# A change to a kernel

A Trainium2 kernel in raw Bass. Each change is traced through the code before it is run; then its result is given, and at the end why.

## The inputs

The reference program's inputs, by name, type and shape:

~~~text
x: float32 [16, 64, 256]
ctx_2048: float32 [16, 64, 256]
mask_BxS2_bk0: bool [16, 64]
g_xattn: float32 [2]
g_ffn: float32 [2]
L0_xattn_w: float32 [256]
L0_xattn_u: float32 [256]
L0_ffn_w_gate_up: float32 [2048, 256]
L0_ffn_w_proj: float32 [256, 1024]
L1_ffn_weight: float32 [256, 256]
L1_ffn_weight_scale: float32 []
L1_ffn_bias: float32 [256]
~~~

## The kernel

This version passes the check below. Parts that the changes do not touch are left out, as marked.

~~~python
from contextlib import ExitStack
import concourse.bass as bass
from concourse import mybir
from concourse.alu_op_type import AluOpType as ALU
ACT = mybir.ActivationFunctionType
AX_X = mybir.AxisListType.X
F32 = mybir.dt.float32
BF16 = mybir.dt.bfloat16
FP16 = mybir.dt.float16
U16 = mybir.dt.uint16
U8 = mybir.dt.uint8
P = 128
LN_EPS = 1e-5
RMS_EPS = 2.0 ** -23
GROUP = 64
SCALE_MIN = 1e-8
WARM_UP = 32
WARM_FFN = 8
WARM_TAIL = 8
WARM_LAST = 10
WEIGHT_CAP = 2.0 ** 59
FP8_MAX = 448.0
# ... lines 23 to 25 left out
MASKED = 1e30
def gated_blocks(nc, x, ctx_in, mask, g_xattn, g_ffn, w_decay, u_bonus, w_gate_up, w_proj,
                 w_lin, w_lin_scale, b_lin, out):
    B, T, C = x.shape
    H = w_proj.shape[1]
    NTOK = B * T
    TILES = NTOK // P
    CHUNKS = 2
    TPC = TILES // CHUNKS
    CT = TPC * P
    BPC = B // CHUNKS
    CH = C // P
    HT = H // P
    RG = 4
    PAIRS = 6
    PARTS = [(0, TPC, 2), (TPC, TPC // 2, 4), (TPC + TPC // 2, TPC // 2, 6)]
    GU_PAIRS = 4
    assert (C, T, H, CT) == (256, 64, 1024, 512)
    with ExitStack() as ctx:
        def sb(name, shape, dt=F32):
            return ctx.enter_context(nc.sbuf_tensor(name, shape, dt))
        def sem(name):
            return ctx.enter_context(nc.semaphore(name))
        ps = ctx.enter_context(nc.psum_tensor("ps", [P, 8, 512], F32))
        xs = sb("xs", [P, TILES, C])
# ... lines 51 to 61 left out
        ident = sb("ident", [P, P])
        group_ones = sb("group_ones", [P, P], BF16)
        group_pick = sb("group_pick", [P, 2], BF16)
        ones_col = sb("ones_col", [P, 1])
        minus_half = sb("minus_half", [P, TPC])
        t_row = sb("t_row", [1, CT], BF16)
        w_row = sb("w_row", [1, C])
        ngrow = sb("ngrow", [1, C])
        ngres = sb("ngres", [1, C])
        ngres2 = sb("ngres2", [1, C])
        ngparts = sb("ngparts", [1, 3, C], BF16)
        wcol = sb("wcol", [P, CH])
        ucol = sb("ucol", [P, CH])
        guard = sb("guard", [P, CH])
        decay_in = sb("decay_in", [P, CH])
        decay = sb("decay", [P, CH])
        bonus = sb("bonus", [P, CH])
        gates = sb("gates", [P, 4])
        tg = sb("tg", [P, 4])
        dec = sb("dec", [P, CH, CT])
        GR = sb("GR", [P, 2, CHUNKS * CH, BPC, T])
        Gs, R = GR[:, 0, :, :, :], GR[:, 1, :, :, :]
        GV = sb("GV", [P, CHUNKS * CH, BPC, T])
        SV = sb("SV", [P, CHUNKS * CH, CT])
# ... lines 86 to 98 left out
        pexp = sb("pexp", [P, 1])
        pscale = sb("pscale", [P, 1])
        rms_eps = sb("rms_eps", [P, 1])
        sil = sb("sil", [P, 2, CT])
        hbuf = sb("hbuf", [P, 2, CT])
        sq = sb("sq", [P, 2, CT])
        sqsum = sb("sqsum", [P, CHUNKS, CT])
        msq = sb("msq", [P, CHUNKS, TPC])
        rinv = sb("rinv", [P, CHUNKS, TPC])
        rcoef = sb("rcoef", [P, CHUNKS, TPC])
        mask_u8 = sb("mask_u8", [P, TILES, T], U8)
        mask_f = sb("mask_f", [P, TILES, T])
        mask_add = sb("mask_add", [P, TILES, T])
        valid = sb("valid", [P, TILES])
        sc = sb("sc", [P, TILES, T])
        scs = sb("scs", [P, TILES, T])
        smax = sb("smax", [P, TILES])
        ssum = sb("ssum", [P, TILES])
        sinv = sb("sinv", [P, TILES])
        scoef = sb("scoef", [P, TILES])
        E = sb("E", [P, TILES, P])
        bias_bc = sb("bias_bc", [P, C])
        bias_g = sb("bias_g", [P, C])
        wls = sb("wls", [P, 1])
        wls_tg = sb("wls_tg", [P, 1])
        wl = sb("wl", [P, CH, C])
        wl_parts = sb("wl_parts", [P, 3, CH, C], BF16)
        amax = sb("amax", [P, len(PARTS)])
        amax1 = sb("amax1", [P, 1])
# ... lines 128 to 133 left out
        ET = wp_raw[:, 0, :]
# ... lines 135 to 138 left out
        squares = [sq[:, 0, :], sq[:, 1, :], S1[:, 1, :], S1[:, 3, :]]
        num = GV
        y = SV
        xn3T = den.rearrange("p (a b) t -> p a (b t)", a=CH)
        xq = wabs[:, 0:2, :]
        res = xs
        in_x = [sem("in_x0"), sem("in_x1")]
        in_ctx = [sem("in_ctx0"), sem("in_ctx1")]
        in_wgu = [sem(f"in_wgu{i}") for i in range(RG)]
        in_wp = sem("in_wp")
        in_wlin = sem("in_wlin")
        in_cols = sem("in_cols")
        in_gates = sem("in_gates")
        in_wls = sem("in_wls")
        in_mask = sem("in_mask")
        in_bias = sem("in_bias")
        ident_0 = sem("ident_0")
        ident_ready = sem("ident_ready")
        const_ready = sem("const_ready")
        group_0 = sem("group_0")
        group_ready = sem("group_ready")
        edges_ready = sem("edges_ready")
# ... lines 161 to 164 left out
        tg_ready = sem("tg_ready")
# ... lines 166 to 233 left out
        bias_ready = sem("bias_ready")
# ... lines 235 to 244 left out
        x_t = x.rearrange("b t c -> (b t) c").rearrange("(i p) c -> p i c", p=P)
        ctx_t = ctx_in.rearrange("b t c -> (b t) c").rearrange("(i p) c -> p i c", p=P)
        out_t = out.rearrange("b t c -> (b t) c").rearrange("(i p) c -> p i c", p=P)
        wgu_t = w_gate_up.rearrange("(g r p) c -> g p r c", g=RG, p=P)
        wp_t = w_proj.rearrange("(d p) h -> p d h", p=P)
        wlin_t = w_lin.rearrange("(o p) i -> p o i", p=P)
        mask_t = mask.rearrange("(i two) m -> two i m", two=2)
        ROW_GROUPS = [0, 2, 1, 3]
        def act_scales(p):
            return p + 1 if p == 0 else p
        LAST_ORDER = (0, 1, 3, 2)
        def by_half(a):
            return a.rearrange("p (c t) -> p c t", c=CH)
        def xqt_block(k):
            return by_half(xqt[:, k, :])
        def xqm_block(k):
            return by_half(xqm[:, k, :])
        def xq_block(k):
            return xq[:, :, 2 * k * P:2 * (k + 1) * P]
        block = ctx.enter_context(nc.Block())
        @block.sync
        def _(sp):
            for h in range(CHUNKS):
                sp.dma_start(xs[:, h * TPC:(h + 1) * TPC, :], x_t[:, h * TPC:(h + 1) * TPC, :]).then_inc(in_x[h], 16)
                if h == 0:
                    sp.dma_start(w_row[:, :], w_decay.rearrange("(a c) -> a c", a=1)).then_inc(in_cols, 16)
                    with nc.allow_non_contiguous_dma(reason="256 channel values onto the partitions"):
                        sp.dma_start(wcol[:, :], w_decay.rearrange("(c p) -> p c", p=P)).then_inc(in_cols, 16)
                        sp.dma_start(ucol[:, :], u_bonus.rearrange("(c p) -> p c", p=P)).then_inc(in_cols, 16)
                sp.dma_start(ctx_sb[:, h * TPC:(h + 1) * TPC, :], ctx_t[:, h * TPC:(h + 1) * TPC, :]).then_inc(in_ctx[h], 16)
                g = ROW_GROUPS[h]
                sp.dma_start(wgu_raw[:, g, :, :], wgu_t[g]).then_inc(in_wgu[g], 16)
            for g in ROW_GROUPS[2:]:
                sp.dma_start(wgu_raw[:, g, :, :], wgu_t[g]).then_inc(in_wgu[g], 16)
            sp.dma_start(wp_raw[:, :, :], wp_t).then_inc(in_wp, 16)
            sp.dma_start(wlin_raw[:, :, :], wlin_t).then_inc(in_wlin, 16)
            sp.dma_start(bias_bc[:, :], b_lin.partition_broadcast(P)).then_inc(in_bias, 16)
            for s in range(2):
                sp.dma_start(mask_u8[64 * s:64 * s + 64, :, :], mask_t[s].partition_broadcast(64)).then_inc(in_mask, 16)
            for k in range(4):
                sp.wait_ge(fin_ready, k + 1)
                sp.dma_start(out_t[:, 2 * k:2 * k + 2, :], res[:, 2 * k:2 * k + 2, :]).then_inc(out_done, 16)
            sp.wait_ge(out_done, 64)
        @block.gpsimd
        def _(pool):
            own = [0]
            def link(ins):
                own[0] += 1
                ins.then_inc(own_p, 1)
                pool.wait_ge(own_p, own[0])
            pool.memset(ident[:, :], 0.0).then_inc(ident_0, 1)
            pool.wait_ge(ident_0, 1)
            pool.affine_select(out=ident[:, :], in_=ident[:, :], compare_op=ALU.not_equal, fill=1.0, base=0,
                               pattern=[[-1, P]], channel_multiplier=1).then_inc(ident_ready, 1)
            pool.memset(minus_half[:, :], -0.5)
            pool.iota(t_row[:, :], pattern=[[0, BPC], [1, T]], base=0, channel_multiplier=0,
                      allow_small_or_imprecise_dtypes=True)
            pool.memset(ones_col[:, :], 1.0).then_inc(const_ready, 1)
            pool.memset(Gs[:, :, :, 0:1], 0.0)
            pool.memset(GV[:, :, :, 0:1], 0.0)
            pool.memset(R[:, :, :, 0:1], 1.0).then_inc(edges_ready, 1)
            pool.memset(dec[:, :, :], 1.0).then_inc(dec_0, 1)
            pool.wait_ge(dec_0, 1)
            pool.memset(dec.rearrange("p c (b t) -> p c b t", t=T)[:, :, :, 0:1], 0.0).then_inc(dec_0, 1)
            def power_and_shift(stage, first, n, count):
                tiles = slice(first, first + n)
                pool.wait_ge(mv_ready[stage], count)
                link(pool.tensor_scalar(ve[:, stage, tiles], mv[:, stage, tiles, 1], LN_EPS, 1.0, ALU.add, ALU.mult))
                link(pool.tensor_tensor(rstd[:, stage, tiles], ve[:, stage, tiles], minus_half[:, 0:n], ALU.pow))
                link(pool.tensor_scalar(nmean[:, tiles], mv[:, stage, tiles, 0], -1.0, 0.0, ALU.mult, ALU.add))
                pool.tensor_tensor(shift[:, tiles], nmean[:, tiles], rstd[:, stage, tiles],
                                   ALU.mult).then_inc(rstd_ready[stage], 1)
            def power(stage, first, n, count):
                tiles = slice(first, first + n)
                pool.wait_ge(mv_ready[stage], count)
                link(pool.tensor_scalar(ve[:, stage, tiles], mv[:, stage, tiles, 1], LN_EPS, 1.0, ALU.add, ALU.mult))
                pool.tensor_tensor(rstd[:, stage, tiles], ve[:, stage, tiles], minus_half[:, 0:n],
                                   ALU.pow).then_inc(rstd_ready[stage], 1)
            def wkv_products(k):
                h, c = k // CH, k % CH
                v = ctxT[:, c, h * CT:(h + 1) * CT].rearrange("p (b t) -> p b t", t=T)
                pool.wait_ge(ctxT_ready, k + 1)
                pool.wait_ge(G_ready, k + 1)
                pool.tensor_tensor(GV[:, k, :, 1:T], Gs[:, k, :, 1:T], v[:, :, 0:T - 1], ALU.mult).then_inc(GV_ready, 1)
            def wkv_out(k):
                pool.wait_ge(Rv_ready, k + 1)
                pool.tensor_tensor(num[:, k, :, :], num[:, k, :, :], SV[:, k, :].rearrange("p (b t) -> p b t", t=T),
                                   ALU.add).then_inc(num_ready, 1)
                pool.wait_ge(num_ready, k + 1)
                pool.wait_ge(inv_ready, k + 1)
                pool.tensor_tensor(y[:, k, :], num[:, k, :, :].rearrange("p b t -> p (b t)"), den[:, k, :],
                                   ALU.mult).then_inc(y_ready, 1)
# ... lines 337 to 339 left out
            for c in range(CH):
                pool.tensor_scalar(dec[:, c, :], dec[:, c, :], decay[:, c:c + 1], 0.0, ALU.mult,
                                   ALU.add).then_inc(dec_ready, 1)
            pool.memset(E[:, :, :], 0.0)
            power(0, TPC, TPC, 2)
            wkv_products(0)
            wkv_products(1)
            wkv_out(0)
            wkv_out(1)
            wkv_products(2)
            wkv_products(3)
            pool.wait_ge(in_mask, 32)
            link(pool.tensor_scalar(mask_f[:, :, :], mask_u8[:, :, :], 1.0, 0.0, ALU.mult, ALU.add))
            pool.tensor_scalar(mask_add[:, :, :], mask_f[:, :, :], -1.0, MASKED, ALU.add, ALU.mult).then_inc(const_ready, 1)
            power_and_shift(1, 0, TPC, 1)
            pool.wait_ge(in_wls, 16)
            pool.wait_ge(tg_ready, 1)
            pool.tensor_tensor(wls_tg[:, :], wls[:, :], tg[:, 3:4], ALU.mult).then_inc(wls_ready, 1)
            pool.wait_ge(gmax_ready, 1)
            pool.partition_all_reduce(gmax_all[:, :], gmax[:, :], P, bass.bass_isa.ReduceOp.max).then_inc(gmax_done, 1)
            pool.wait_ge(in_bias, 16)
            pool.tensor_scalar(bias_g[:, :], bias_bc[:, :], tg[:, 3:4], 0.0, ALU.mult, ALU.add).then_inc(bias_ready, 1)
            def weight_part(n):
                if n == 0:
                    pool.wait_ge(wl_f, 1)
                    ins = pool.tensor_scalar(wl_parts[:, 0, :, :], wl[:, :, :], 1.0, 0.0, ALU.mult, ALU.add)
                elif n == 1:
                    ins = pool.tensor_tensor(wl_res[:, 0, :, :], wl[:, :, :], wl_parts[:, 0, :, :], ALU.subtract)
                elif n == 2:
                    ins = pool.tensor_scalar(wl_parts[:, 1, :, :], wl_res[:, 0, :, :], 1.0, 0.0, ALU.mult, ALU.add)
                else:
                    ins = pool.tensor_tensor(wl_parts[:, 2, :, :], wl_res[:, 0, :, :], wl_parts[:, 1, :, :], ALU.subtract)
                ins.then_inc(wl_ready, 1)
            def sum_squares(h):
                for j in range(HT):
                    pool.wait_ge(sq_ready, h * HT + j + 1)
                    if j == 0:
                        pool.tensor_scalar(sqsum[:, h, :], squares[0], 1.0, 0.0, ALU.mult, ALU.add).then_inc(sqsum_ready, 1)
                    else:
                        pool.wait_ge(sqsum_ready, h * HT + j)
                        pool.tensor_tensor(sqsum[:, h, :], sqsum[:, h, :], squares[j % 4], ALU.add).then_inc(sqsum_ready, 1)
                    if h == 0 and j == 1:
                        wkv_out(2)
# ... lines 383 to 393 left out
            def rms_power(h):
                pool.wait_ge(msq_ready, h + 1)
                pool.tensor_tensor(rinv[:, h, :], msq[:, h, :], minus_half[:, :], ALU.pow).then_inc(rinv_ready, 1)
            def part_power(stage, q):
                power(stage, PARTS[q][0], PARTS[q][1], q + 1)
# ... lines 399 to 406 left out
            pool.wait_ge(amax_ready, 1)
            pool.partition_all_reduce(amax_all[:, :], amax1[:, :], P, bass.bass_isa.ReduceOp.max).then_inc(amax_done, 1)
            pool.wait_ge(xqf_ready, 1)
            pool.wait_ge(xqm_ready, 1)
            pool.tensor_tensor(xqt_block(3), xqt_block(3), xqm_block(3), ALU.add).then_inc(xqs_ready, 1)
            pool.wait_ge(xqs_ready, 1)
            pool.tensor_tensor(xq_block(3), xqt_block(3), xqm_block(3), ALU.subtract).then_inc(xq_ready[1], 1)
        @block.scalar
        def _(act):
            act.dma_start(gates[:, 0:2], g_xattn.partition_broadcast(P)).then_inc(in_gates, 16)
            act.dma_start(gates[:, 2:4], g_ffn.partition_broadcast(P)).then_inc(in_gates, 16)
            act.dma_start(wls[:, :], w_lin_scale.partition_broadcast(P)).then_inc(in_wls, 16)
            act.wait_ge(in_gates, 32)
            act.activation(tg[:, :], gates[:, :], ACT.Tanh).then_inc(tg_ready, 1)
            act.preload_act_table_set("natural_log_exp_and_others")
            act.wait_ge(cols_ready, 1)
            act.activation(decay[:, :], decay_in[:, :], ACT.Exp).then_inc(decay_exp, 1)
            def front_values(h):
                for c in range(CH):
                    act.wait_ge(vT_ready, CH * h + c + 1)
                    act.activation(ctxT[:, c, h * CT:(h + 1) * CT], ps[:, 2 + c, :], ACT.Copy).then_inc(ctxT_ready, 1)
            def front_keys(h):
                if h == 0:
                    act.wait_ge(edges_ready, 1)
                for c in range(CH):
                    k = CH * h + c
                    kps = ps[:, c, :].rearrange("p (b t) -> p b t", t=T)
                    act.wait_ge(kT_ready, k + 1)
                    act.activation(Gs[:, k, :, 1:T], kps[:, :, 0:T - 1], ACT.Exp).then_inc(G_ready, 1)
                    act.activation(R[:, k, :, 1:T], kps[:, :, 1:T], ACT.Exp, bias=bonus[:, c:c + 1]).then_inc(R_ready, 1)
            def invert(k):
                act.wait_ge(den_ready, k + 1)
                act.activation(den[:, k, :], den[:, k, :], ACT.Ln).then_inc(ln_den, 1)
                act.wait_ge(ln_den, k + 1)
                act.activation(den[:, k, :], den[:, k, :], ACT.Exp, scale=-1.0).then_inc(inv_ready, 1)
            def ln_apply(stage, first, n, count):
                act.wait_ge(rstd_ready[stage], count)
                for i in range(first, first + n):
                    ins = act.activation(xn[:, i, :], res[:, i, :], ACT.Identity, scale=rstd[:, stage, i:i + 1],
                                         bias=shift[:, i:i + 1])
                ins.then_inc(xn_ready_act, 1)
            def weights_in(p):
                act.wait_ge(wT_ps, p + 1)
                act.activation(wT[:, p, :], ps[:, 4:6, :].rearrange("p a b -> p (a b)"), ACT.Copy).then_inc(wT_ready, 1)
            def scales_in(p):
                act.wait_ge(wsum_ps, p + 1)
                act.activation(wscale[:, p, :], ps[:, 6:8, :].rearrange("p a b -> p (a b)"), ACT.Copy,
                               scale=1.0 / GROUP).then_inc(wsc_raw, 1)
            def xn_high(h):
                for c in range(CH):
                    act.wait_ge(xnT_ps, CH * h + c + 1)
                    act.activation(xhi[:, h, c, :], ps[:, 2 + c, :], ACT.Copy).then_inc(xhi_ready, 1)
# ... lines 459 to 480 left out
            def ffn_front(n):
                b = n % 2
                act.wait_ge(gate_ps, n + 1)
                if n >= 2:
                    act.wait_ge(h_ready, n - 1)
                act.activation(sil[:, b, :], ps[:, 4 + 2 * b, :], ACT.Silu).then_inc(sil_ready, 1)
            def ffn_back(n):
                h, j, b = n // HT, n % HT, n % 2
                act.wait_ge(h_ready, n + 1)
                act.activation(hhi[:, h, j, :], hbuf[:, b, :], ACT.Copy).then_inc(hhi_ready, 1)
                if n >= 4:
                    act.wait_ge(sqsum_ready, n - 3)
                act.activation(squares[n % 4], hbuf[:, b, :], ACT.Square).then_inc(sq_ready, 1)
            def columns(q):
                first, n, bank = PARTS[q]
                return slice(first * P, (first + n) * P), n * P, bank
            def linear_weight():
                act.wait_ge(wlT_ps, 1)
                act.wait_ge(wls_ready, 1)
                act.activation(wl[:, :, :].rearrange("p c o -> p (c o)"), ps[:, 3, :], ACT.Copy,
                               scale=wls_tg[:, 0:1]).then_inc(wl_f, 1)
            def q_in(q):
                cols, n, bank = columns(q)
                for c in range(CH):
                    act.wait_ge(qT_ps, CH * q + c + 1)
                    act.activation(qT[:, c, cols], ps[:, bank + c, 0:n], ACT.Copy).then_inc(qT_ready, 1)
# ... lines 507 to 520 left out
            def softmax_exp(h):
                act.wait_ge(scs_ready, h + 1)
                for s in range(2):
                    r = slice(64 * s, 64 * s + 64)
                    act.activation(E[r, h * TPC:(h + 1) * TPC, 64 * s:64 * s + 64], scs[r, h * TPC:(h + 1) * TPC, :],
                                   ACT.Exp).then_inc(E_ready, 1)
            def attn_in(q):
                cols, n, bank = columns(q)
                act.wait_ge(ET_ps, q + 1)
                act.activation(ET[:, cols], ps[:, bank + 1, 0:n], ACT.Copy).then_inc(ET_ready, 1)
            def xn3_in(q):
                cols, n, bank = columns(q)
                for c in range(CH):
                    act.wait_ge(xn3T_ps, CH * q + c + 1)
                    act.activation(xn3T[:, c, cols], ps[:, bank + c, 0:n], ACT.Copy).then_inc(xn3T_ready, 1)
# ... lines 536 to 548 left out
            def over_scale(out, k, done):
                act.activation(out, xn3T[:, :, 2 * k * P:2 * (k + 1) * P], ACT.Copy,
                               scale=finv[:, 0:1]).then_inc(done, 1)
            for n, k in enumerate(LAST_ORDER):
                over_scale(by_half(xqe[:, k, :]), k, xqb_ready)
                if k == 3:
                    over_scale(xqt_block(3), 3, xqf_ready)
            for k in range(4):
                act.wait_ge(lin_ps, k + 1)
                act.activation(res[:, 2 * k:2 * k + 2, :].rearrange("p i c -> p (i c)"), ps[:, k, :], ACT.Copy).then_inc(fin_ready, 1)
        @block.tensor
        def _(pe):
            def front_values(h):
                pe.wait_ge(in_ctx[h], 16)
                for c in range(CH):
                    if h > 0:
                        pe.wait_ge(ctxT_ready, CH * (h - 1) + c + 1)
                    for i in range(TPC):
                        t = pe.transpose(ps[:, 2 + c, i * P:(i + 1) * P],
                                         ctx_sb[:, h * TPC + i, c * P:(c + 1) * P], ident[:, :])
                    t.then_inc(vT_ready, 1)
            def front_keys(h):
                pe.wait_ge(xn_ready[0], h + 1)
                if h == 0:
                    pe.wait_ge(guard_rows, 5)
                    pe.wait_ge(const_ready, 1)
                for c in range(CH):
                    if h > 0:
                        pe.wait_ge(R_ready, CH * (h - 1) + c + 1)
                    for i in range(TPC):
                        pe.matmul(ps[:, c, i * P:(i + 1) * P], xn[:, h * TPC + i, c * P:(c + 1) * P], ident[:, :],
                                  start=(i == 0), stop=False, skip_group_check=True)
                    for part in range(3):
                        mm = pe.matmul(ps[:, c, :], ngparts[0:1, part, c * P:(c + 1) * P], t_row[0:1, :],
                                       start=False, stop=(part == 2), skip_group_check=True)
                    mm.then_inc(kT_ready, 1)
            def weight_transposes(p):
                if p < GU_PAIRS:
                    g = ROW_GROUPS[p]
                    pe.wait_ge(in_wgu[g], 16)
                else:
                    pe.wait_ge(in_wp, 16)
                if p > 0:
                    pe.wait_ge(wT_ready, p)
                for a in range(2):
                    for i in range(4):
                        if p < GU_PAIRS:
                            src = wgu_raw[:, g, i, a * P:(a + 1) * P]
                        else:
                            ht = 4 * (p - GU_PAIRS) + 2 * a + i // 2
                            src = wp_raw[:, i % 2, ht * P:(ht + 1) * P]
                        t = pe.transpose(ps[:, 4 + a, i * P:(i + 1) * P], src, ident[:, :])
                t.then_inc(wT_ps, 1)
            def weight_sums(p):
                pe.wait_ge(wabs_ready, p + 1)
                if p == 2:
                    pe.wait_ge(wsc_ready, 2)
                elif p > 0:
                    pe.wait_ge(wsc_raw, act_scales(p - 1))
                for a in range(2):
                    mm = pe.matmul(ps[:, 6 + a, :], group_ones[:, :], wabs[:, p, a * 512:(a + 1) * 512],
                                   start=True, stop=True)
                mm.then_inc(wsum_ps, 1)
            def scale_picks():
                pe.wait_ge(wsc_ready, GU_PAIRS)
                pe.wait_ge(wT_ready, PAIRS)
                for p in range(GU_PAIRS):
                    for q in range(8):
                        n = 2 * (8 * (2 * (p % 2) + p // 2) + q)
                        mm = pe.matmul(ps[:, 5, n:n + 2], wscale[:, p, q * P:(q + 1) * P], group_pick[:, :],
                                       start=True, stop=True)
                mm.then_inc(gmax_ps, 1)
            def y_back(h):
                bank = 2
# ... lines 623 to 686 left out
            def square_sums(h):
                bank = (2, 4)[h]
                pe.wait_ge(sqsum_ready, HT * (h + 1))
                for i in range(TPC):
                    mm = pe.matmul(ps[:, bank, i:i + 1], sqsum[:, h, i * P:(i + 1) * P], ones_col[:, :],
                                   start=True, stop=True)
                mm.then_inc(msq_ps, 1)
# ... lines 694 to 704 left out
            def probs_back(q):
                first, n, bank = PARTS[q]
                pe.wait_ge(E_ready, 2 if q == 0 else 4)
                for i in range(n):
                    t = pe.transpose(ps[:, bank + 1, i * P:(i + 1) * P], E[:, first + i, :], ident[:, :])
                t.then_inc(ET_ps, 1)
            def attend(q):
                first, n, bank = PARTS[q]
                pe.wait_ge(sc_read, 1 if q == 0 else 2)
                pe.wait_ge(ET_ready, q + 1)
                for i in range(n):
                    o = (i % 2) * C
                    mm = pe.matmul(ps[:, bank + i // 2, o:o + C], ET[:, (first + i) * P:(first + i + 1) * P],
                                   ctx_sb[:, first + i, :], start=True, stop=True)
                mm.then_inc(att_ps, 1)
            def linear_weight():
                pe.wait_ge(in_wlin, 16)
                for c in range(CH):
                    for o in range(2):
                        t = pe.transpose(ps[:, 3, c * C + o * P:c * C + (o + 1) * P],
                                         wlin_raw[:, o, c * P:(c + 1) * P], ident[:, :])
                t.then_inc(wlT_ps, 1)
            def residual_back(k):
                for i in range(2):
                    pe.matmul(ps[:, k, i * C:(i + 1) * C], ident[:, :], bias_g[:, :], start=(i == 0), stop=False,
                              skip_group_check=True)
                for i in range(2):
                    pe.matmul(ps[:, k, i * C:(i + 1) * C], ident[:, :], res[:, 2 * k + i, :], start=False, stop=False,
                              skip_group_check=True)
            def keep_warm(n, bank, data):
                for _ in range(n):
                    pe.matmul(ps[:, bank, :], group_ones[:, :], data[:, 0, 0:512], start=True, stop=True)
            pe.wait_ge(ident_ready, 1)
            for _ in range(WARM_UP):
                pe.transpose(ps[:, 7, 0:P], ident[:, :], ident[:, :])
            front_values(0)
            weight_transposes(0)
            front_keys(0)
            pe.wait_ge(group_ready, 1)
            weight_transposes(1)
            weight_sums(0)
            front_values(1)
# ... lines 747 to 828 left out
            for k in range(4):
                pe.wait_ge(xq_ready[k == 3], 1 if k == 3 else k + 1)
                for i in range(2):
                    n = 2 * k + i
                    for c in range(CH):
                        for part in range(3):
                            mm = pe.matmul(ps[:, k, i * C:(i + 1) * C], xq[:, c, n * P:(n + 1) * P],
                                           wl_parts[:, part, c, :], start=False, stop=(c == CH - 1 and part == 2),
                                           skip_group_check=True)
                mm.then_inc(lin_ps, 1)
        @block.vector
        def _(dve):
            own = [0]
            def step(ins):
                own[0] += 1
                ins.then_inc(own_v, 1)
                return own[0]
            def after(count):
                dve.wait_ge(own_v, count)
            flat = "p b t -> p (b t)"
            def ln_stats(stage, first, n):
                last = None
                for i in range(first, first + n):
                    now = step(dve.bn_stats(stats[:, i, :], res[:, i, :]))
                    if i > first:
                        after(last)
                        step(dve.bn_aggr(mv[:, stage, i - 1, :], stats[:, i - 1, :]))
                    last = now
                after(last)
                dve.bn_aggr(mv[:, stage, first + n - 1, :], stats[:, first + n - 1, :]).then_inc(mv_ready[stage], 1)
            def ln_apply(stage, first, n, count):
                dve.wait_ge(mv_ready[stage], count)
                dve.wait_ge(rstd_ready[stage], count)
                for i in range(first, first + n):
                    ins = dve.tensor_scalar(xn[:, i, :], res[:, i, :], mv[:, stage, i, 0:1], rstd[:, stage, i:i + 1],
                                            ALU.subtract, ALU.mult)
                ins.then_inc(xn_ready[stage], 1)
            def wkv_weights(k):
                c = k % CH
                dve.wait_ge(G_ready, k + 1)
                if k < CH:
                    dve.wait_ge(dec_ready, c + 1)
                return step(dve.tensor_tensor_scan(S1[:, k, :], dec[:, c, :], Gs[:, k, :, :].rearrange(flat), 0.0,
                                                   ALU.mult, ALU.add))
            def wkv_denominator(k, s1):
                after(s1)
                dve.wait_ge(R_ready, k + 1)
                dve.scalar_tensor_tensor(out=den[:, k, :], in0=R[:, k, :, :].rearrange(flat), scalar=WEIGHT_CAP,
                                         in1=S1[:, k, :], op0=ALU.min, op1=ALU.add).then_inc(den_ready, 1)
# ... lines 878 to 887 left out
            def wkv(k):
                wkv_denominator(k, wkv_weights(k))
                wkv_values(k)
            def residual(stage, first, n, bank, coef, count):
                for i in range(n):
                    o = (i % 2) * C
                    ins = dve.scalar_tensor_tensor(out=res[:, first + i, :], in0=ps[:, bank + i // 2, o:o + C],
                                                   scalar=coef(first + i), in1=res[:, first + i, :],
                                                   op0=ALU.mult, op1=ALU.add)
                ins.then_inc(res_ready[stage], 1)
                dve.wait_ge(res_ready[stage], count)
            def mix_out(h):
                dve.wait_ge(tg_ready, 1)
                dve.wait_ge(yT_ready, 2 * h + 2)
                residual(1, h * TPC, TPC, 2, lambda i: tg[:, 0:1], h + 1)
            def weights_abs(p):
                dve.wait_ge(wT_ready, p + 1)
                dve.tensor_scalar(wabs[:, p, :].bitcast(U16), wT[:, p, :].bitcast(U16), 0x7FFF, None,
                                  ALU.bitwise_and).then_inc(wabs_ready, 1)
            def weights_clip(p):
                dve.wait_ge(wsc_raw, act_scales(p))
                dve.tensor_scalar(wscale[:, p, :], wscale[:, p, :], SCALE_MIN, None, ALU.max).then_inc(wsc_ready, 1)
            def weights_scale(p):
                dve.wait_ge(wsum_ps, p + 1)
                dve.tensor_scalar(wscale[:, p, :], ps[:, 6:8, :].rearrange("p a b -> p (a b)"), 1.0 / GROUP, SCALE_MIN,
                                  ALU.mult, ALU.max).then_inc(wsc_ready, 1)
            def quant_sign(p):
                b = p % 2
                dve.wait_ge(wmag_ready, p + 1)
                dve.tensor_scalar(wsign[:, b, :].bitcast(U16), wT[:, p, :].bitcast(U16), 0x8000, None,
                                  ALU.bitwise_and).then_inc(wsign_ready, 1)
                dve.wait_ge(wsign_ready, p + 1)
                dve.tensor_tensor(wT[:, p, :].bitcast(U16), wmask[:, b, :].bitcast(U16), wsign[:, b, :].bitcast(U16),
                                  ALU.bitwise_or).then_inc(wq_ready, 1)
            def quant_here_0(p):
                b = p % 2
                dve.wait_ge(wsc_ready, p + 1)
                dve.wait_ge(wsum_ps, p + 1)
                if p >= 2:
                    dve.wait_ge(wq_ready, p - 1)
                after(step(dve.tensor_tensor(wmask[:, b, :], wscale[:, p, :], wabs[:, p, :], ALU.subtract)))
                dve.tensor_tensor(wsign[:, b, :], wmask[:, b, :], wabs[:, p, :], ALU.is_lt).then_inc(own_mask, 1)
            def quant_here_1(p):
                b = p % 2
                dve.wait_ge(own_mask, p + 1)
                after(step(dve.tensor_tensor(wmask[:, b, :], wabs[:, p, :], wmask[:, b, :], ALU.add)))
                dve.tensor_tensor(wmask[:, b, :], wmask[:, b, :], wsign[:, b, :], ALU.mult).then_inc(wmag_ready, 1)
            def quant_here(p):
                quant_here_0(p)
                quant_here_1(p)
            def xn_low(h):
                for c in range(CH):
                    dve.wait_ge(xhi_ready, CH * h + c + 1)
                    dve.tensor_tensor(xlo[:, h, c, :], ps[:, 2 + c, :], xhi[:, h, c, :], ALU.subtract).then_inc(xlo_ready, 1)
# ... lines 942 to 950 left out
            def ffn_low(n):
                h, j, b = n // HT, n % HT, n % 2
                dve.wait_ge(hhi_ready, n + 1)
                dve.tensor_tensor(hlo[:, h, j, :], hbuf[:, b, :], hhi[:, h, j, :], ALU.subtract).then_inc(hlo_ready, 1)
            def mean_square(h):
                dve.wait_ge(msq_ps, h + 1)
                dve.tensor_scalar(msq[:, h, :], ps[:, (2, 4)[h], 0:TPC], 1.0 / H, rms_eps[:, 0:1], ALU.mult,
                                  ALU.add).then_inc(msq_ready, 1)
            def ffn_coef(h):
                dve.wait_ge(rinv_ready, h + 1)
                after(step(dve.tensor_scalar(rcoef[:, h, :], rinv[:, h, :], tg[:, 2:3], None, ALU.mult)))
            def ffn_out(q):
                first, n, _ = PARTS[q]
                dve.wait_ge(proj_ps, 1 + (q > 0))
                residual(2, first, n, (first % TPC) // 2, lambda i: rcoef[:, i // TPC, i % TPC:i % TPC + 1], q + 1)
# ... lines 966 to 981 left out
            def softmax_out(h):
                tiles = slice(h * TPC, (h + 1) * TPC)
                dve.wait_ge(E_ready, 2 * (h + 1))
                after(step(dve.tensor_reduce(ssum[:, tiles], E[:, tiles, :], AX_X, ALU.add)))
                after(step(dve.reciprocal(sinv[:, tiles], ssum[:, tiles])))
                after(step(dve.scalar_tensor_tensor(out=scoef[:, tiles], in0=sinv[:, tiles], scalar=tg[:, 1:2],
                                                    in1=valid[:, tiles], op0=ALU.mult, op1=ALU.mult)))
            def attn_out(q):
                first, n, bank = PARTS[q]
                dve.wait_ge(att_ps, q + 1)
                residual(3, first, n, bank, lambda i: scoef[:, i:i + 1], q + 1)
            def part_stats(stage, q):
                ln_stats(stage, PARTS[q][0], PARTS[q][1])
            def part_apply(stage, q):
                ln_apply(stage, PARTS[q][0], PARTS[q][1], q + 1)
# ... lines 997 to 1011 left out
            def gate_up_bound():
                dve.wait_ge(gmax_ps, 1)
                dve.tensor_reduce(gmax[:, :], ps[:, 5, 0:64].rearrange("p (g n) -> p g n", g=2), AX_X,
                                  ALU.max).then_inc(gmax_ready, 1)
            def power_of_two():
                dve.wait_ge(gmax_done, 1)
                after(step(dve.tensor_tensor(prod[:, :], gmax_all[:, 0:1], gmax_all[:, 1:2], ALU.mult)))
                after(step(dve.tensor_scalar(pexp[:, :].bitcast(mybir.dt.uint32), prod[:, :].bitcast(mybir.dt.uint32),
                                             0x7F800000, None, ALU.bitwise_and)))
                after(step(dve.reciprocal(prod[:, :], pexp[:, :])))
                after(step(dve.tensor_scalar(pscale[:, :], prod[:, :], 0.25, None, ALU.mult)))
                dve.tensor_scalar(rms_eps[:, :], pscale[:, :], pscale[:, 0:1], RMS_EPS, ALU.mult, ALU.mult)
            dve.wait_ge(in_x[0], 16)
            ln_stats(0, 0, TPC)
            dve.wait_ge(in_cols, 48)
            n1 = step(dve.tensor_scalar(guard[:, :], wcol[:, :], 0.0, None, ALU.max))
            dve.tensor_scalar(decay_in[:, :], wcol[:, :], 0.0, None, ALU.min).then_inc(cols_ready, 1)
            dve.tensor_scalar(ngrow[:, :], w_row[:, :], -1.0, 0.0, ALU.mult, ALU.min).then_inc(guard_rows, 1)
            dve.wait_ge(guard_rows, 1)
            dve.tensor_copy(ngparts[:, 0, :], ngrow[:, :]).then_inc(guard_rows, 1)
            after(n1)
            dve.tensor_tensor(bonus[:, :], ucol[:, :], guard[:, :], ALU.add)
            dve.wait_ge(guard_rows, 2)
            dve.tensor_tensor(ngres[:, :], ngrow[:, :], ngparts[:, 0, :], ALU.subtract).then_inc(guard_rows, 1)
            dve.wait_ge(guard_rows, 3)
            dve.tensor_copy(ngparts[:, 1, :], ngres[:, :]).then_inc(guard_rows, 1)
            dve.wait_ge(guard_rows, 4)
            dve.tensor_tensor(ngparts[:, 2, :], ngres[:, :], ngparts[:, 1, :], ALU.subtract).then_inc(guard_rows, 1)
            ln_apply(0, 0, TPC, 1)
            dve.wait_ge(in_x[1], 16)
            ln_stats(0, TPC, TPC)
            weights_abs(0)
            ln_apply(0, TPC, TPC, 2)
            wkv(0)
            weights_abs(1)
            weights_clip(0)
# ... lines 1048 to 1070 left out
            for n in range(CHUNKS * HT):
# ... lines 1072 to 1088 left out
                if n == 5:
                    ln_apply(1, TPC + TPC // 2, TPC // 2, 2)
                    quant_here(5)
                    quant_sign(5)
                if n == 7:
                    xn_low(1)
                if n == HT:
                    dve.wait_ge(const_ready, 2)
                    dve.tensor_reduce(valid[:, :], mask_f[:, :, :], AX_X, ALU.max)
                if n == HT + 1:
                    mean_square(0)
                if n == HT + 2:
                    ffn_coef(0)
                    ffn_out(0)
                if n == HT + 3:
# ... lines 1104 to 1137 left out
            def exponent(k):
                dve.wait_ge(xqb_ready, LAST_ORDER.index(k) + 1)
                return step(dve.tensor_scalar(xqe[:, k, :].bitcast(U16), xqe[:, k, :].bitcast(U16), 0x7F80, None,
                                              ALU.bitwise_and))
            def rounder(k, e):
                after(e)
                return dve.tensor_scalar(xqm[:, k, :], xqe[:, k, :], FP8_LEAST_NORMAL, FP8_MAGIC, ALU.max, ALU.mult)
            def shifted(k, m):
                after(m)
                dve.scalar_tensor_tensor(out=xqt_block(k), in0=xn3T[:, :, 2 * k * P:2 * (k + 1) * P],
                                         scalar=finv[:, 0:1], in1=xqm_block(k), op0=ALU.mult,
                                         op1=ALU.add).then_inc(xqt_ready, 1)
            def rounded(k):
                dve.wait_ge(xqt_ready, k + 1)
                dve.tensor_tensor(xq_block(k), xqt_block(k), xqm_block(k), ALU.subtract).then_inc(xq_ready[0], 1)
# ... lines 1153 to 1164 left out
_INS = ['x', 'ctx_2048', 'mask_BxS2_bk0', 'g_xattn', 'g_ffn', 'L0_xattn_w', 'L0_xattn_u', 'L0_ffn_w_gate_up',
        'L0_ffn_w_proj', 'L1_ffn_weight', 'L1_ffn_weight_scale', 'L1_ffn_bias']
_OUTS = [((16, 64, 256), 'float32')]
def kernel(**inputs):
# ... lines 1169 to 1174 left out
    for name in _INS:
# ... lines 1176 to 1179 left out
        args.append(nc.dram_tensor(f"in_{name}_dram", a.shape, _mybir.dt.from_np(a.dtype), kind="ExternalInput").ap())
    for i, (shape, dtype) in enumerate(_OUTS):
        dt = _mybir.dt.from_np(_np.dtype(dtype))
        args.append(nc.dram_tensor(f"out_{i}_dram", shape, dt, kind="ExternalOutput").ap())
# ... lines 1184 to 1188 left out
~~~

## The check

Each version is built for the chip and then run in the instruction-level simulator with its race detector on. The run must end, and the outputs must be finite and agree with the reference within bounds. A version can fail by a data race, a semaphore race, a deadlock, NaN or inf, wrong values, a read of memory that it has not written, or a refusal by the build. The simulator fills memory that was never written with NaN and refuses most reads of bytes that still belong to an earlier tile.

## Change 1, to the kernel above

~~~diff
--- before.py
+++ after.py
@@ -68,15 +68,21 @@
         w_row = sb("w_row", [1, C])
         ngrow = sb("ngrow", [1, C])
         ngres = sb("ngres", [1, C])
-        ngres2 = sb("ngres2", [1, C])
         ngparts = sb("ngparts", [1, 3, C], BF16)
-        wcol = sb("wcol", [P, CH])
-        ucol = sb("ucol", [P, CH])
+        u_row = sb("u_row", [1, C])
+        b_row = sb("b_row", [1, C])
+        bg_row = sb("bg_row", [1, C])
+        g_row = sb("g_row", [1, 8])
+        ones_row = sb("ones_row", [1, P])
+        ones_row_b = sb("ones_row_b", [1, T], BF16)
+        masked_bias = sb("masked_bias", [P, 1])
+        wcol, ucol = ps[:, 6, 0:CH], ps[:, 6, CH:2 * CH]
+        gate_cols, wls_col = ps[:, 3, 4:8], ps[:, 3, 8:9]
+        mask_ps = ps[:, 7, :]
         guard = sb("guard", [P, CH])
         decay_in = sb("decay_in", [P, CH])
         decay = sb("decay", [P, CH])
         bonus = sb("bonus", [P, CH])
-        gates = sb("gates", [P, 4])
         tg = sb("tg", [P, 4])
         dec = sb("dec", [P, CH, CT])
         GR = sb("GR", [P, 2, CHUNKS * CH, BPC, T])
@@ -102,12 +108,12 @@
         sil = sb("sil", [P, 2, CT])
         hbuf = sb("hbuf", [P, 2, CT])
         sq = sb("sq", [P, 2, CT])
+        m_row = sil[0:1, 0, 0:CT // 2].bitcast(U8).rearrange("a (i s m) -> a i s m", i=TILES, s=2)
+        mb_row = hbuf[0:1, 0, :].bitcast(BF16).rearrange("a (i s m) -> a i s m", i=TILES, s=2)
         sqsum = sb("sqsum", [P, CHUNKS, CT])
         msq = sb("msq", [P, CHUNKS, TPC])
         rinv = sb("rinv", [P, CHUNKS, TPC])
         rcoef = sb("rcoef", [P, CHUNKS, TPC])
-        mask_u8 = sb("mask_u8", [P, TILES, T], U8)
-        mask_f = sb("mask_f", [P, TILES, T])
         mask_add = sb("mask_add", [P, TILES, T])
         valid = sb("valid", [P, TILES])
         sc = sb("sc", [P, TILES, T])
@@ -117,8 +123,6 @@
         sinv = sb("sinv", [P, TILES])
         scoef = sb("scoef", [P, TILES])
         E = sb("E", [P, TILES, P])
-        bias_bc = sb("bias_bc", [P, C])
-        bias_g = sb("bias_g", [P, C])
         wls = sb("wls", [P, 1])
         wls_tg = sb("wls_tg", [P, 1])
         wl = sb("wl", [P, CH, C])
@@ -142,16 +146,17 @@
         xn3T = den.rearrange("p (a b) t -> p a (b t)", a=CH)
         xq = wabs[:, 0:2, :]
         res = xs
-        in_x = [sem("in_x0"), sem("in_x1")]
+        in_x = [sem(f"in_x{i}") for i in range(3)]
         in_ctx = [sem("in_ctx0"), sem("in_ctx1")]
         in_wgu = [sem(f"in_wgu{i}") for i in range(RG)]
         in_wp = sem("in_wp")
         in_wlin = sem("in_wlin")
-        in_cols = sem("in_cols")
-        in_gates = sem("in_gates")
-        in_wls = sem("in_wls")
+        in_rows = sem("in_rows")
         in_mask = sem("in_mask")
-        in_bias = sem("in_bias")
+        mask_row = sem("mask_row")
+        mask_ps_ready = sem("mask_ps_ready")
+        mask_ready = sem("mask_ready")
+        cols_ps = sem("cols_ps")
         ident_0 = sem("ident_0")
         ident_ready = sem("ident_ready")
         const_ready = sem("const_ready")
@@ -248,7 +253,7 @@
         wgu_t = w_gate_up.rearrange("(g r p) c -> g p r c", g=RG, p=P)
         wp_t = w_proj.rearrange("(d p) h -> p d h", p=P)
         wlin_t = w_lin.rearrange("(o p) i -> p o i", p=P)
-        mask_t = mask.rearrange("(i two) m -> two i m", two=2)
+        mask_t = mask.rearrange("(a i two) m -> a i two m", a=1, two=2)
         ROW_GROUPS = [0, 2, 1, 3]
         def act_scales(p):
             return p + 1 if p == 0 else p
@@ -265,12 +270,11 @@
         @block.sync
         def _(sp):
             for h in range(CHUNKS):
-                sp.dma_start(xs[:, h * TPC:(h + 1) * TPC, :], x_t[:, h * TPC:(h + 1) * TPC, :]).then_inc(in_x[h], 16)
                 if h == 0:
-                    sp.dma_start(w_row[:, :], w_decay.rearrange("(a c) -> a c", a=1)).then_inc(in_cols, 16)
-                    with nc.allow_non_contiguous_dma(reason="256 channel values onto the partitions"):
-                        sp.dma_start(wcol[:, :], w_decay.rearrange("(c p) -> p c", p=P)).then_inc(in_cols, 16)
-                        sp.dma_start(ucol[:, :], u_bonus.rearrange("(c p) -> p c", p=P)).then_inc(in_cols, 16)
+                    for q in range(2):
+                        sp.dma_start(xs[:, 2 * q:2 * q + 2, :], x_t[:, 2 * q:2 * q + 2, :]).then_inc(in_x[q], 16)
+                else:
+                    sp.dma_start(xs[:, TPC:TILES, :], x_t[:, TPC:TILES, :]).then_inc(in_x[2], 16)
                 sp.dma_start(ctx_sb[:, h * TPC:(h + 1) * TPC, :], ctx_t[:, h * TPC:(h + 1) * TPC, :]).then_inc(in_ctx[h], 16)
                 g = ROW_GROUPS[h]
                 sp.dma_start(wgu_raw[:, g, :, :], wgu_t[g]).then_inc(in_wgu[g], 16)
@@ -278,9 +282,6 @@
                 sp.dma_start(wgu_raw[:, g, :, :], wgu_t[g]).then_inc(in_wgu[g], 16)
             sp.dma_start(wp_raw[:, :, :], wp_t).then_inc(in_wp, 16)
             sp.dma_start(wlin_raw[:, :, :], wlin_t).then_inc(in_wlin, 16)
-            sp.dma_start(bias_bc[:, :], b_lin.partition_broadcast(P)).then_inc(in_bias, 16)
-            for s in range(2):
-                sp.dma_start(mask_u8[64 * s:64 * s + 64, :, :], mask_t[s].partition_broadcast(64)).then_inc(in_mask, 16)
             for k in range(4):
                 sp.wait_ge(fin_ready, k + 1)
                 sp.dma_start(out_t[:, 2 * k:2 * k + 2, :], res[:, 2 * k:2 * k + 2, :]).then_inc(out_done, 16)
@@ -297,9 +298,14 @@
             pool.affine_select(out=ident[:, :], in_=ident[:, :], compare_op=ALU.not_equal, fill=1.0, base=0,
                                pattern=[[-1, P]], channel_multiplier=1).then_inc(ident_ready, 1)
             pool.memset(minus_half[:, :], -0.5)
+            pool.memset(masked_bias[:, :], -MASKED)
+            pool.memset(ones_row[:, :], 1.0)
+            pool.memset(ones_row_b[:, :], 1.0)
             pool.iota(t_row[:, :], pattern=[[0, BPC], [1, T]], base=0, channel_multiplier=0,
                       allow_small_or_imprecise_dtypes=True)
             pool.memset(ones_col[:, :], 1.0).then_inc(const_ready, 1)
+            pool.wait_ge(in_mask, 16)
+            pool.tensor_scalar(mb_row[:, :, :, :], m_row[:, :, :, :], 1.0, 0.0, ALU.mult, ALU.add).then_inc(mask_row, 1)
             pool.memset(Gs[:, :, :, 0:1], 0.0)
             pool.memset(GV[:, :, :, 0:1], 0.0)
             pool.memset(R[:, :, :, 0:1], 1.0).then_inc(edges_ready, 1)
@@ -348,17 +354,12 @@
             wkv_out(1)
             wkv_products(2)
             wkv_products(3)
-            pool.wait_ge(in_mask, 32)
-            link(pool.tensor_scalar(mask_f[:, :, :], mask_u8[:, :, :], 1.0, 0.0, ALU.mult, ALU.add))
-            pool.tensor_scalar(mask_add[:, :, :], mask_f[:, :, :], -1.0, MASKED, ALU.add, ALU.mult).then_inc(const_ready, 1)
             power_and_shift(1, 0, TPC, 1)
-            pool.wait_ge(in_wls, 16)
             pool.wait_ge(tg_ready, 1)
             pool.tensor_tensor(wls_tg[:, :], wls[:, :], tg[:, 3:4], ALU.mult).then_inc(wls_ready, 1)
             pool.wait_ge(gmax_ready, 1)
             pool.partition_all_reduce(gmax_all[:, :], gmax[:, :], P, bass.bass_isa.ReduceOp.max).then_inc(gmax_done, 1)
-            pool.wait_ge(in_bias, 16)
-            pool.tensor_scalar(bias_g[:, :], bias_bc[:, :], tg[:, 3:4], 0.0, ALU.mult, ALU.add).then_inc(bias_ready, 1)
+            pool.tensor_scalar(bg_row[:, :], b_row[:, :], tg[0:1, 3:4], 0.0, ALU.mult, ALU.add).then_inc(bias_ready, 1)
             def weight_part(n):
                 if n == 0:
                     pool.wait_ge(wl_f, 1)
@@ -413,11 +414,20 @@
             pool.tensor_tensor(xq_block(3), xqt_block(3), xqm_block(3), ALU.subtract).then_inc(xq_ready[1], 1)
         @block.scalar
         def _(act):
-            act.dma_start(gates[:, 0:2], g_xattn.partition_broadcast(P)).then_inc(in_gates, 16)
-            act.dma_start(gates[:, 2:4], g_ffn.partition_broadcast(P)).then_inc(in_gates, 16)
-            act.dma_start(wls[:, :], w_lin_scale.partition_broadcast(P)).then_inc(in_wls, 16)
-            act.wait_ge(in_gates, 32)
-            act.activation(tg[:, :], gates[:, :], ACT.Tanh).then_inc(tg_ready, 1)
+            act.dma_start(w_row[:, :], w_decay.rearrange("(a c) -> a c", a=1)).then_inc(in_rows, 16)
+            act.dma_start(u_row[:, :], u_bonus.rearrange("(a c) -> a c", a=1)).then_inc(in_rows, 16)
+            act.dma_start(g_row[:, 0:2], g_xattn.rearrange("(a c) -> a c", a=1)).then_inc(in_rows, 16)
+            act.dma_start(g_row[:, 2:4], g_ffn.rearrange("(a c) -> a c", a=1)).then_inc(in_rows, 16)
+            act.dma_start(g_row[:, 4:5], w_lin_scale.rearrange("(a c) -> a c", a=1)).then_inc(in_rows, 16)
+            act.dma_start(b_row[:, :], b_lin.rearrange("(a c) -> a c", a=1)).then_inc(in_rows, 16)
+            act.dma_start(m_row[:, :, :, :], mask_t).then_inc(in_mask, 16)
+            act.wait_ge(cols_ps, 1)
+            act.activation(wls[:, :], wls_col, ACT.Copy)
+            act.activation(tg[:, :], gate_cols, ACT.Tanh).then_inc(tg_ready, 1)
+            act.wait_ge(const_ready, 1)
+            act.wait_ge(mask_ps_ready, 1)
+            act.activation(mask_add.rearrange("p i m -> p (i m)"), mask_ps, ACT.Identity, scale=MASKED,
+                           bias=masked_bias[:, 0:1]).then_inc(mask_ready, 1)
             act.preload_act_table_set("natural_log_exp_and_others")
             act.wait_ge(cols_ready, 1)
             act.activation(decay[:, :], decay_in[:, :], ACT.Exp).then_inc(decay_exp, 1)
@@ -558,7 +568,20 @@
                 act.activation(res[:, 2 * k:2 * k + 2, :].rearrange("p i c -> p (i c)"), ps[:, k, :], ACT.Copy).then_inc(fin_ready, 1)
         @block.tensor
         def _(pe):
+            def spread_rows():
+                pe.wait_ge(const_ready, 1)
+                pe.wait_ge(in_rows, 96)
+                for c in range(CH):
+                    pe.matmul(wcol[:, c:c + 1], w_row[0:1, c * P:(c + 1) * P], ones_row[0:1, 0:1], start=True, stop=True)
+                    pe.matmul(ucol[:, c:c + 1], u_row[0:1, c * P:(c + 1) * P], ones_row[0:1, 0:1], start=True, stop=True)
+                pe.matmul(ps[:, 3, 4:9], ones_row[0:1, :], g_row[0:1, 0:5], start=True, stop=True).then_inc(cols_ps, 1)
+                pe.wait_ge(mask_row, 1)
+                for half in range(2):
+                    mm = pe.matmul(ps[64 * half:64 * half + 64, 7, :], ones_row_b[0:1, :], mb_row[0:1, :, half, :],
+                                   start=True, stop=True)
+                mm.then_inc(mask_ps_ready, 1)
             def front_values(h):
+                pe.wait_ge(tg_ready, 1)
                 pe.wait_ge(in_ctx[h], 16)
                 for c in range(CH):
                     if h > 0:
@@ -601,6 +624,8 @@
                 t.then_inc(wT_ps, 1)
             def weight_sums(p):
                 pe.wait_ge(wabs_ready, p + 1)
+                if p == 0:
+                    pe.wait_ge(mask_ready, 1)
                 if p == 2:
                     pe.wait_ge(wsc_ready, 2)
                 elif p > 0:
@@ -726,7 +751,7 @@
                 t.then_inc(wlT_ps, 1)
             def residual_back(k):
                 for i in range(2):
-                    pe.matmul(ps[:, k, i * C:(i + 1) * C], ident[:, :], bias_g[:, :], start=(i == 0), stop=False,
+                    pe.matmul(ps[:, k, i * C:(i + 1) * C], ones_row[0:1, :], bg_row[0:1, :], start=(i == 0), stop=False,
                               skip_group_check=True)
                 for i in range(2):
                     pe.matmul(ps[:, k, i * C:(i + 1) * C], ident[:, :], res[:, 2 * k + i, :], start=False, stop=False,
@@ -737,6 +762,7 @@
             pe.wait_ge(ident_ready, 1)
             for _ in range(WARM_UP):
                 pe.transpose(ps[:, 7, 0:P], ident[:, :], ident[:, :])
+            spread_rows()
             front_values(0)
             weight_transposes(0)
             front_keys(0)
@@ -849,6 +875,8 @@
             def ln_stats(stage, first, n):
                 last = None
                 for i in range(first, first + n):
+                    if stage == 0 and i % 2 == 0 and i <= TPC:
+                        dve.wait_ge(in_x[i // 2], 16)
                     now = step(dve.bn_stats(stats[:, i, :], res[:, i, :]))
                     if i > first:
                         after(last)
@@ -1021,9 +1049,11 @@
                 after(step(dve.reciprocal(prod[:, :], pexp[:, :])))
                 after(step(dve.tensor_scalar(pscale[:, :], prod[:, :], 0.25, None, ALU.mult)))
                 dve.tensor_scalar(rms_eps[:, :], pscale[:, :], pscale[:, 0:1], RMS_EPS, ALU.mult, ALU.mult)
-            dve.wait_ge(in_x[0], 16)
+            dve.wait_ge(mask_ready, 1)
+            after(step(dve.tensor_reduce(valid[:, :], mask_add[:, :, :], AX_X, ALU.max)))
+            dve.tensor_scalar(valid[:, :], valid[:, :], 0.0, None, ALU.is_ge)
             ln_stats(0, 0, TPC)
-            dve.wait_ge(in_cols, 48)
+            dve.wait_ge(cols_ps, 1)
             n1 = step(dve.tensor_scalar(guard[:, :], wcol[:, :], 0.0, None, ALU.max))
             dve.tensor_scalar(decay_in[:, :], wcol[:, :], 0.0, None, ALU.min).then_inc(cols_ready, 1)
             dve.tensor_scalar(ngrow[:, :], w_row[:, :], -1.0, 0.0, ALU.mult, ALU.min).then_inc(guard_rows, 1)
@@ -1038,7 +1068,6 @@
             dve.wait_ge(guard_rows, 4)
             dve.tensor_tensor(ngparts[:, 2, :], ngres[:, :], ngparts[:, 1, :], ALU.subtract).then_inc(guard_rows, 1)
             ln_apply(0, 0, TPC, 1)
-            dve.wait_ge(in_x[1], 16)
             ln_stats(0, TPC, TPC)
             weights_abs(0)
             ln_apply(0, TPC, TPC, 2)
@@ -1092,9 +1121,6 @@
                     quant_sign(5)
                 if n == 7:
                     xn_low(1)
-                if n == HT:
-                    dve.wait_ge(const_ready, 2)
-                    dve.tensor_reduce(valid[:, :], mask_f[:, :, :], AX_X, ALU.max)
                 if n == HT + 1:
                     mean_square(0)
                 if n == HT + 2:
~~~

### Trace

1. Hunks in order.
 - Buffers: `ngres2`, `gates`, `mask_u8`, `mask_f`, `bias_bc` and `bias_g` go. Row tiles `u_row`, `b_row`, `bg_row`, `g_row`, `ones_row` and `ones_row_b` come, and the [P, 1] `masked_bias`. `wcol`/`ucol` become bank 6 columns 0:4, the gates and scale become bank 3 columns 4:9, and the mask becomes bank 7.
 - `m_row` and `mb_row` alias `sil` and `hbuf`.
 - Semaphores: `in_x` becomes three; `in_rows`, `mask_row`, `mask_ps_ready`, `mask_ready` and `cols_ps` are new; four input semaphores go.
 - SP: x in three transfers; small loads removed.
 - Pool: three memsets, the mask row cast, the old mask block removed, `bg_row` replaces `bias_g`.
 - ACT: row loads, `wls` copy, Tanh from PSUM, `mask_add` from PSUM.
 - PE: `spread_rows`, a `tg_ready` wait, a `mask_ready` wait, K=1 bias matmul.
 - DVE: waits inside `ln_stats`, `valid` computed first, the block at `n == HT` removed.

2. Space. Per partition, removed: 1024+8+8+16+512+2048+1024+1024 = 5664 bytes. Added: 3·1024+32+512+128+4 = 3748. SBUF use falls. Semaphores grow by two net.

3. Alias shapes. `sil[0:1, 0, 0:CT // 2]` is 256 fp32 = 1024 bytes, viewed as 8·2·64 = 1024 U8. `hbuf[0:1, 0, :]` is 512 fp32 = 1024 BF16, also 8·2·64. Both fit exactly. The mask source `(a i two) m` has 16 rows, giving [1, 8, 2, 64].

4. Does anything write `sil` or `hbuf` while the mask uses them? The DMA fills `m_row`; Pool waits `in_mask` 16 and casts, incrementing `mask_row`. PE waits `mask_row` 1, reads `mb_row` twice, and increments `mask_ps_ready` on the second matmul; the Trainium skill states that matmuls complete in program order. ACT waits `mask_ps_ready` before any `Silu` into `sil`. DVE passes `dve.wait_ge(mask_ready, 1)` long before any FFN write of `hbuf`. Both are ordered.

5. Start-up waits, followed for a cycle. Pool: `ident_0`, then memsets, `const_ready` 1, then `in_mask` 16, which depends only on an ACT-issued DMA. ACT issues seven DMAs before its first wait. PE: `ident_ready`, `const_ready` 1, `in_rows` 96 (six transfers of 16), `cols_ps`, then `mask_row`. ACT: `cols_ps` 1, `tg_ready`, `const_ready` 1, `mask_ps_ready` 1, `mask_ready`, then `cols_ready`. DVE: `mask_ready`, statistics, `cols_ps`, `cols_ready`. PE waits `tg_ready` in `front_values`, after all of `spread_rows`. Nothing ACT needs before `mask_ready` comes from DVE, so no cycle exists.

6. `const_ready` now ends at 1 instead of 2. The only printed wait for 2 is the removed `dve.wait_ge(const_ready, 2)`. Remaining printed waits ask for 1. `scores` and `softmax_in` are left out, so any wait there cannot be checked; `mask_add` readers on DVE are covered by the early `mask_ready` wait.

7. Bank 3. PE writes columns 4:9, incrementing `cols_ps`. ACT reads column 8 (`wls`), then 4:8 (`tg`), incrementing `tg_ready`. PE's next printed write of bank 3 is `front_values(0)` at c=1, behind `pe.wait_ge(tg_ready, 1)`. ACT is a strict FIFO, so the earlier copy precedes the Tanh. No collision.

8. Bank 6. The four one-column matmuls each use `start=True, stop=True`. Would a later start spoil an earlier column? The Trainium skill says that a first matmul clears only written-bits over the bank and leaves the data, and nothing accumulates here. The results stand. DVE reads `wcol` and `ucol` after `cols_ps` 1, which sits on a later PE matmul. The next bank 6 write is `weight_sums(0)`, which waits `wabs_ready` 1; `weights_abs(0)` follows `bonus` in DVE order, with many waits between. Closed.

9. Bank 7. The warm-up transposes and the mask matmuls are both PE. ACT reads after `mask_ps_ready`; `weight_sums(0)` waits `mask_ready` before writing banks 6 and 7. All 512 columns on both 64-partition halves are written: half 0 to partitions 0..63, half 1 to 64..127. Column i·64+m on half s holds mask[2i+s, m], the same placement as the old `mask_u8`. The halves are separate column tiles. The moving operand is [1, 8, 64] against output [64, 512]: 512 elements both, a stepped read that the operand form allows. Whether the builder insists on equal dims is not visible.

10. Mask values. The old form was (m−1)·1e30. The new is fma(m, 1e30, −1e30), with an immediate scale and a memset bias. Does m=1 give exactly zero? An immediate is fp32 and the bias tile is fp32, so both round to the same number and the result is 0. For m=0 it is −1e30. `valid` becomes max ≥ 0, so 1.0 or 0.0 as before. Were the scale held in double, the residue would be negative and `valid` would vanish; the fp32 immediate closes that.

11. `valid` in place: `after(step(dve.tensor_reduce(...)))` waits on the reduction before the compare reads it. The compare has no increment, but `softmax_out` reads it after many later `own_v` waits on the same queue.

12. `ln_stats` waits: first=0 takes `in_x[0]` at i=0 and `in_x[1]` at i=2; first=4 takes `in_x[2]` at i=4; i=6 exceeds TPC. Tiles 4..7 arrive in one transfer. Later stages skip the test. Removed `in_x[1]` is thereby replaced.

13. Removed waits. `w_row` on DVE was covered by `in_cols` 48; now by `cols_ps`, whose PE producer waited `in_rows` 96. `b_row` and `wls` on Pool: `tg_ready` comes from ACT after `cols_ps`, so `in_rows` 96 precedes it, and the `wls` copy precedes Tanh. `masked_bias`, `ones_row` and `ones_row_b` are memset before the `ones_col` increment of `const_ready`; each Pool core takes its share in order and the increment joins all cores.

14. Column contents. wcol[p, c] = w_row[c·128+p], matching the old `(c p) -> p c`. Gates columns are 0:2 xattn and 2:4 ffn, with the scale at 4, which is bank column 8. `wls_tg` uses tg column 3 as before.

15. `residual_back`: `ones_row` [1,128] against `bg_row` [1,256] gives the bias on all 128 partitions. i=0 starts the bank; i=1 overwrites clear bits over disjoint columns; the residual then accumulates. This equals the identity form. The `bias_ready` waiter is left out, but its count of 1 is unchanged.

16. Operand legality. Pool touches only SBUF (`m_row`, `mb_row`, `b_row`, `tg`). `bonus` takes one PSUM and one SBUF input. DMAs end in SBUF. Matmul pairs are fp32/fp32 or bf16/bf16.

17. Weighing. No fault emerged. The riskiest new access is the mask in bank 7 with its aliased rows, closed by `pe.wait_ge(mask_ready, 1)` and DVE's early `mask_ready` wait. Remaining doubt is the multi-dimensional moving operand, partition-64 output rules in the builder, and unprinted users of old names. The forecast is that the version will pass.

Verdict before the run: it passes the check (chance of passing: 80 in 100).

### Result

The version passed the check.

## Why change 1 passed

A near version failed with a data race:

~~~text
PsumBankConflict: PSUM bank conflict (core 0): Activation READ(ps) and the earlier DVE READ(ps) both use PSUM bank 7, partitions 0-31, and nothing orders them: the earlier instruction is DVE instruction #7 and engine Activation is only synchronized with DVE instructions through #0.
Prior Instruction I-1329 : DVE TensorReduce wait:S[mask_ps_ready]>=1 out=[dt.float32@valid_set:[[8, 128], [1, 8]]] in=[dt.float32@ps_set+3584:[[4096, 128], [64, 8], [1, 64]]] op=AluOpType.max axis=AxisListType.X 
[cut]
~~~

From that version to this one:

~~~diff
--- before.py
+++ after.py
@@ -78,5 +78,5 @@
         masked_bias = sb("masked_bias", [P, 1])
         wcol, ucol = ps[:, 6, 0:CH], ps[:, 6, CH:2 * CH]
-        gate_cols, wls_col = ps[:, 6, 4:8], ps[:, 6, 8:9]
+        gate_cols, wls_col = ps[:, 3, 4:8], ps[:, 3, 8:9]
         mask_ps = ps[:, 7, :]
         guard = sb("guard", [P, CH])
@@ -575,5 +575,5 @@
                     pe.matmul(wcol[:, c:c + 1], w_row[0:1, c * P:(c + 1) * P], ones_row[0:1, 0:1], start=True, stop=True)
                     pe.matmul(ucol[:, c:c + 1], u_row[0:1, c * P:(c + 1) * P], ones_row[0:1, 0:1], start=True, stop=True)
-                pe.matmul(ps[:, 6, 4:9], ones_row[0:1, :], g_row[0:1, 0:5], start=True, stop=True).then_inc(cols_ps, 1)
+                pe.matmul(ps[:, 3, 4:9], ones_row[0:1, :], g_row[0:1, 0:5], start=True, stop=True).then_inc(cols_ps, 1)
                 pe.wait_ge(mask_row, 1)
                 for half in range(2):
@@ -582,4 +582,5 @@
                 mm.then_inc(mask_ps_ready, 1)
             def front_values(h):
+                pe.wait_ge(tg_ready, 1)
                 pe.wait_ge(in_ctx[h], 16)
                 for c in range(CH):
@@ -625,5 +626,4 @@
                 pe.wait_ge(wabs_ready, p + 1)
                 if p == 0:
-                    pe.wait_ge(tg_ready, 1)
                     pe.wait_ge(mask_ready, 1)
                 if p == 2:
@@ -1050,6 +1050,7 @@
                 after(step(dve.tensor_scalar(pscale[:, :], prod[:, :], 0.25, None, ALU.mult)))
                 dve.tensor_scalar(rms_eps[:, :], pscale[:, :], pscale[:, 0:1], RMS_EPS, ALU.mult, ALU.mult)
-            dve.wait_ge(mask_ps_ready, 1)
-            dve.tensor_reduce(valid[:, :], mask_ps.rearrange("p (i m) -> p i m", m=T), AX_X, ALU.max)
+            dve.wait_ge(mask_ready, 1)
+            after(step(dve.tensor_reduce(valid[:, :], mask_add[:, :, :], AX_X, ALU.max)))
+            dve.tensor_scalar(valid[:, :], valid[:, :], 0.0, None, ALU.is_ge)
             ln_stats(0, 0, TPC)
             dve.wait_ge(cols_ps, 1)
~~~

The easiest place to break was the mask in PSUM bank 7, which two engines need. In the near version DVE took `valid` straight from `mask_ps`, and its `TensorReduce` waited only for `S[mask_ps_ready]>=1`. The ACT activation that makes `mask_add` waits for the same semaphore, so either read could run while the other did. The message reports that pair: Activation READ and DVE READ, bank 7, partitions 0-31, unordered. Two reads count: the Trainium skill's PSUM page says that any two engines on one bank and quadrant collide, reads included.

This version has DVE pass `dve.wait_ge(mask_ready, 1)` first and then reduces `mask_add[:, :, :]`, which lies in SBUF. ACT is now the only reader of bank 7 there, and `mask_ready` is raised by its completed instruction. The compare `ALU.is_ge` with 0.0 recovers the 0/1 flag: `mask_add` is 0 where the mask is 1 and -1e30 where it is 0.

A likely sibling in bank 6 also goes (not run): the near version's ACT read gates there, while DVE reads `wcol`, both after `cols_ps`. Gates and scale now lie in bank 3, and the `mask_ready` wait alone would also order DVE behind those ACT reads.

On a chip. No chip run of this version is shown, and a pass in the simulator leaves that open.

The trace in hindsight. The forecast was right. Step 17 names the deciding access, with steps 4, 6 and 11 giving the order: `mask_ready` before DVE's reduction, then a wait before the compare. Recounted: 5664 bytes removed, 3748 added; four semaphores gone and six added; 1024 mask elements fit both aliases; `in_rows` reaches 96 from six transfers. The trace never asked why `valid` is taken from `mask_add` and not from `mask_ps`, and never says that two reads of one bank collide, though the `mask_ready` order it gives keeps DVE behind the ACT read. The pass settles, for the checker, the doubts over the [1, 8, 64] moving operand, the output at partition 64 and the scale's precision in step 10. Step 6 rested on left-out `scores` and `softmax_in`, and step 15 on an unprinted `bias_ready` waiter; the run ended without a fault from either.

To carry over. When a change stages data in a PSUM bank for several engines, check every pair of engines that touch that bank and quadrant, two readers included; a shared wait on the producer does not order them, while reading one engine's SBUF copy after its semaphore does.
